# A change to a kernel

A Trainium2 kernel in Tile for eight cores. Each change is traced through the code before it is run; then its result is given, and at the end why.

## The inputs

From the reference program:

~~~python
kernel_name = 'mk_adj_preln_d4_adj_64_1af81e'
~~~

The reference program's inputs, by name, type and shape, before any split over the cores:

~~~text
x: bfloat16 [4096, 64]
adj: bfloat16 [4096, 4096]
L0_gnn_r: bfloat16 [1]
L0_gnn_w_att: bfloat16 [128, 1]
L0_gnn_b_att: bfloat16 [1]
L1_gnn_W: bfloat16 [128, 64]
L1_gnn_b: bfloat16 [64]
L2_gnn_W: bfloat16 [2, 128, 64]
L3_gnn_weight: bfloat16 [64, 64]
L3_gnn_bias: bfloat16 [64]
~~~

## The kernel

This version passes the check below.

~~~python
import contextlib
import concourse.bass as bass
from concourse import mybir
from concourse.masks import make_identity
F32 = mybir.dt.float32
BF = mybir.dt.bfloat16
I16 = mybir.dt.int16
ALU = mybir.AluOpType
AF = mybir.ActivationFunctionType
AX = mybir.AxisListType.X
GROUPS = [list(range(8))]
K = 84
BIG = 1.0e9
TMAX = 0.9999998807907104
ATMAX2 = 16.635532333438686
YMIN = 1.0e-7
FLOOR = 5.0e-8
PSC = 2.0 ** -20
def input_shard_spec():
    rows = (("core_a", "core_b", "hbm"), None)
    return {"adj": rows, "x": rows}
def kernel(tc, ins, outs):
    nc = tc.nc
    x, adj = ins["x"], ins["adj"]
    out = outs[0]
    V, A, G, PE = nc.vector, nc.scalar, nc.gpsimd, nc.tensor
    def load_table(set_id):
        A.add_instruction(mybir.InstLoadActFuncSet(
            name=nc.get_next_instruction_name(), engine=mybir.EngineType.Activation,
            ins=[], outs=[], act_func_set_id=set_id))
    with tc.sbuf_pool(name="cst", bufs=1) as cst, tc.sbuf_pool(name="wrk", bufs=2) as wrk, \
            contextlib.ExitStack() as es, \
            tc.manual_schedule(engines={mybir.EngineType.Activation, mybir.EngineType.PE}):
        stp = es.enter_context(tc.sbuf_pool(name="stp", bufs=1))
        def ct(shape, dt, name):
            return cst.tile(shape, dt, name=name)
        def bc(ap, n=4, d=64):
            return ap.unsqueeze(2).broadcast_to([128, n, d])
        xo = ct([128, 4, 64], BF, "xo")
        nc.sync.dma_start(out=xo[:], in_=x.rearrange("(s p) d -> p s d", p=128))
        rb = ct([128, 1], BF, "rb")
        nc.scalar.dma_start(out=rb[:], in_=ins["L0_gnn_r"][:].partition_broadcast(128))
        wat = ct([128, 128], BF, "wat")
        nc.scalar.dma_start(out=wat[:], in_=ins["L0_gnn_w_att"][:, 0].partition_broadcast(128))
        bb = ct([128, 1], BF, "bb")
        nc.sync.dma_start(out=bb[:], in_=ins["L0_gnn_b_att"][:].partition_broadcast(128))
        load_table(6)
        idn = ct([128, 128], BF, "idn")
        make_identity(nc, idn[:])
        epsv = ct([128, 1], F32, "epsv")
        V.memset(epsv[:], 1e-5)
        lnb = ct([128, 1], F32, "lnb")
        V.memset(lnb[:], 1.0e-25)
        def s4(name):
            return ct([128, 4], F32, name)
        def s1(name):
            return ct([128, 1], F32, name)
        rf = s1("rf")
        V.tensor_copy(out=rf[:], in_=rb[:])
        bf = s1("bf")
        V.tensor_copy(out=bf[:], in_=bb[:])
        c = s1("c")
        V.tensor_tensor(out=c[:], in0=rf[:], in1=rf[:], op=ALU.mult)
        V.reciprocal(out=c[:], in_=c[:])
        nc_ = s1("nc_")
        V.tensor_scalar(out=nc_[:], in0=c[:], scalar1=-1.0, scalar2=None, op0=ALU.mult)
        c2 = s1("c2")
        V.tensor_scalar(out=c2[:], in0=c[:], scalar1=2.0, scalar2=None, op0=ALU.mult)
        rabs = s1("rabs")
        V.scalar_tensor_tensor(out=rabs[:], in0=rf[:], scalar=-1.0, in1=rf[:], op0=ALU.mult, op1=ALU.max)
        sc = s1("sc")
        V.reciprocal(out=sc[:], in_=rabs[:])
        lsc = s1("lsc")
        A.activation(out=lsc[:], in_=sc[:], func=AF.Ln)
        nlsc = s1("nlsc")
        V.tensor_scalar(out=nlsc[:], in0=lsc[:], scalar1=-1.0, scalar2=None, op0=ALU.mult)
        lmx = s1("lmx")
        V.tensor_scalar(out=lmx[:], in0=rabs[:], scalar1=1.0 - 0.004, scalar2=None, op0=ALU.mult)
        A.activation(out=lmx[:], in_=lmx[:], func=AF.Ln)
        JT = ct([128, 8, 512], BF, "JT")
        V.memset(JT[:], 0.0)
        IT = ct([128, 4, 512], BF, "IT")
        V.memset(IT[:], 0.0)
        jn = stp.tile([128, 4, K], BF, name="jn")
        G.memset(jn[:], 0.0)
        G.memset(jn[:, :, 76:79], 1.0)
        gn32 = ct([128, 4, 34], F32, "gn")
        G.memset(gn32[:], 0.0)
        gn = gn32[:].bitcast(BF)
        IN = stp.tile([128, 4, 4, K], BF, name="IN")
        G.memset(IN[:], 0.0)
        G.memset(IN[:, 3, :, 81:84], 1.0)
        sm = s4("sm")
        V.tensor_reduce(out=sm[:], in_=xo[:], axis=AX, op=ALU.add)
        V.tensor_scalar(out=sm[:], in0=sm[:], scalar1=-1.0 / 64, scalar2=None, op0=ALU.mult)
        xc = stp.tile([128, 4, 64], F32, name="xc")
        V.tensor_tensor(out=xc[:], in0=xo[:], in1=bc(sm[:]), op=ALU.add)
        sq = stp.tile([128, 4, 64], F32, name="sq")
        V.tensor_tensor(out=sq[:], in0=xc[:], in1=xc[:], op=ALU.mult)
        s2 = s4("s2")
        V.tensor_reduce(out=s2[:], in_=sq[:], axis=AX, op=ALU.add)
        A.activation(out=s2[:], in_=s2[:], func=AF.Ln, scale=1.0 / 64, bias=epsv[:])
        rstd = s4("rstd")
        A.activation(out=rstd[:], in_=s2[:], func=AF.Exp, scale=-0.5)
        h = gn[:, :, 0:64]
        V.scalar_tensor_tensor(out=h, in0=xc[:], scalar=0.0, in1=bc(rstd[:]), op0=ALU.max, op1=ALU.mult)
        V.tensor_tensor(out=sq[:], in0=h, in1=h, op=ALU.mult)
        ybb = ct([128, 4, 3], F32, "ybb")
        y2 = ybb[:, :, 0]
        V.tensor_reduce(out=ybb[:, :, 0:1], in_=sq[:], axis=AX, op=ALU.add)
        G.tensor_copy(out=jn[:, :, 0:64], in_=h)
        ly = s4("ly")
        V.tensor_scalar(out=ly[:], in0=y2, scalar1=1e-15, scalar2=None, op0=ALU.max)
        A.activation(out=ly[:], in_=ly[:], func=AF.Ln)
        nn = s4("nn")
        A.activation(out=nn[:], in_=ly[:], func=AF.Exp, scale=0.5)
        tau = s4("tau")
        A.activation(out=tau[:], in_=ly[:], func=AF.Exp, scale=-0.5)
        bj = s4("bj")
        V.tensor_scalar(out=bj[:], in0=y2, scalar1=nc_[:], scalar2=1.0, op0=ALU.mult, op1=ALU.add)
        sgn = ct([128, 4, 2], F32, "sgn")
        pos, neg = sgn[:, :, 0], sgn[:, :, 1]
        V.tensor_scalar(out=pos, in0=bj[:], scalar1=0.0, scalar2=None, op0=ALU.is_ge)
        V.tensor_scalar(out=neg, in0=bj[:], scalar1=0.0, scalar2=None, op0=ALU.is_lt)
        babs = s4("babs")
        V.scalar_tensor_tensor(out=babs[:], in0=bj[:], scalar=-1.0, in1=bj[:], op0=ALU.mult, op1=ALU.max)
        V.tensor_scalar(out=babs[:], in0=babs[:], scalar1=FLOOR, scalar2=None, op0=ALU.max)
        V.tensor_scalar(out=nn[:], in0=nn[:], scalar1=sc[:], scalar2=TMAX, op0=ALU.mult, op1=ALU.min)
        lp = s4("lp")
        A.activation(out=lp[:], in_=nn[:], func=AF.Ln, bias=1.0)
        lm = s4("lm")
        A.activation(out=lm[:], in_=nn[:], func=AF.Ln, scale=-1.0, bias=1.0)
        load_table(2)
        rbabs = gn32[:, :, 33]
        V.reciprocal(out=rbabs, in_=babs[:])
        g1 = s4("g1")
        V.tensor_scalar(out=g1[:], in0=y2, scalar1=c[:], scalar2=1.0, op0=ALU.mult, op1=ALU.add)
        V.tensor_copy(out=gn[:, :, 64], in_=g1[:])
        V.tensor_tensor(out=gn[:, :, 65], in0=g1[:], in1=gn[:, :, 64], op=ALU.subtract)
        pr = stp.tile([128, 2, 4, 64], BF, name="pr")
        lr = ct([128, 2, 4], F32, "lr")
        for a in range(2):
            V.tensor_tensor(out=pr[:, a], in0=h, in1=wat[:, 64 * a:64 * a + 64].unsqueeze(1).broadcast_to([128, 4, 64]), op=ALU.mult)
        V.tensor_reduce(out=lr[:], in_=pr[:], axis=AX, op=ALU.add)
        V.tensor_tensor(out=ybb[:, :, 1:3], in0=sgn[:], in1=bc(babs[:], 4, 2), op=ALU.mult)
        def split3(E, src, dst, cols, n, tag):
            a, m, l = cols
            r = ct([128, 4, n], F32, "sp" + tag)
            E.tensor_copy(out=dst[:, :, a:a + n], in_=src)
            E.tensor_tensor(out=r[:], in0=src, in1=dst[:, :, a:a + n], op=ALU.subtract)
            E.tensor_copy(out=dst[:, :, m:m + n], in_=r[:])
            E.tensor_tensor(out=dst[:, :, l:l + n], in0=r[:], in1=dst[:, :, m:m + n], op=ALU.subtract)
        split3(V, ybb[:], jn, (64, 67, 70), 3, "y")
        V.tensor_copy(out=jn[:, :, 73:75], in_=jn[:, :, 64:65].broadcast_to([128, 4, 2]))
        V.tensor_copy(out=jn[:, :, 75:76], in_=jn[:, :, 67:68])
        V.tensor_copy(out=jn[:, :, 79:81], in_=sgn[:])
        V.tensor_tensor(out=lp[:], in0=lp[:], in1=lm[:], op=ALU.subtract)
        V.tensor_scalar(out=lp[:], in0=lp[:], scalar1=rabs[:], scalar2=0.5, op0=ALU.mult, op1=ALU.mult)
        V.tensor_tensor(out=tau[:], in0=tau[:], in1=lp[:], op=ALU.mult)
        V.tensor_tensor(out=lr[:], in0=lr[:], in1=tau[:].unsqueeze(1).broadcast_to([128, 2, 4]), op=ALU.mult)
        split3(V, lr[:, 1, :].unsqueeze(2), jn, (81, 82, 83), 1, "r")
        jt = stp.tile([K, 512], BF, name="jt")
        GN32 = ct([128, 8, 4, 34], F32, "GN")
        GN = GN32[:].bitcast(BF)
        adjT = ct([128, 32, 512], BF, "adjT")
        with tc.psum_pool(name="pst", bufs=1) as pst:
            pt = pst.tile([K, 4, 128], BF, name="pt")
            for s in range(4):
                PE.transpose(pt[:, s, :], jn[:, s, :], idn[:])
            V.tensor_copy(out=jt[:], in_=pt[:].rearrange("p a b -> p (a b)"))
            with tc.collective(replica_groups=GROUPS, shared_outs=[GN32[:], JT[0:K]], sems=2) as cc:
                rg, ra = cc.sems
                cc.remote_dma_broadcast_einops(GN32[:].rearrange("p r s f -> p r (s f)"), gn32[:].rearrange("p s f -> p (s f)"),
                                               remote_sem=rg, repeat="R p f -> S p R f")
                cc.remote_dma_broadcast_einops(JT[0:K], jt[:], remote_sem=ra, repeat="R p f -> S p R f")
                cc.wait_inc(rg, 16, acquire=[GN32[:]])
                cc.wait_inc(ra, 16, acquire=[JT[0:K]])
            G.tensor_tensor(out=jt[0:1, 0:8], in0=GN[0:1, :, 0, 0], in1=JT[0:1, :, 0], op=ALU.add)
            G.tensor_copy(out=gn[0:1, 0, 0:1], in_=jn[0:1, 0, 0:1])
            G.tensor_tensor(out=adjT[0:1, 0:32:4, 0], in0=jt[0:1, 0:8], in1=gn[0:1, 0, 0:1].broadcast_to([1, 8]), op=ALU.add)
            for q in range(8):
                nc.sync.dma_start_transpose(out=adjT[:, 4 * q:4 * q + 4, :], in_=adj[:, 512 * q:512 * q + 512])
            lown = s4("lown")
            V.tensor_scalar(out=lown[:], in0=lr[:, 0, :], scalar1=bf[:], scalar2=None, op0=ALU.add)
            split3(V, lown[:].unsqueeze(2), IN[:, 3, :, :], (76, 77, 78), 1, "l")
            kap = s4("kap")
            V.tensor_scalar(out=kap[:], in0=rbabs, scalar1=c[:], scalar2=None, op0=ALU.mult)
            km2 = s4("km2")
            V.tensor_scalar(out=km2[:], in0=kap[:], scalar1=-2.0, scalar2=None, op0=ALU.mult)
            hs = stp.tile([128, 4, 64], F32, name="hs")
            V.tensor_tensor(out=hs[:], in0=jn[:, :, 0:64], in1=bc(km2[:]), op=ALU.mult)
            V.tensor_copy(out=IN[:, 0, :, 0:64], in_=hs[:])
            V.tensor_tensor(out=IN[:, 1, :, 0:64], in0=hs[:], in1=IN[:, 0, :, 0:64], op=ALU.subtract)
            split3(V, kap[:].unsqueeze(2), IN[:, 0, :, :], (64, 73, 74), 1, "k")
            V.tensor_copy(out=IN[:, 0, :, 67:68], in_=IN[:, 0, :, 64:65])
            V.tensor_copy(out=IN[:, 0, :, 70:71], in_=IN[:, 0, :, 64:65])
            V.tensor_copy(out=IN[:, 0, :, 75:76], in_=IN[:, 0, :, 73:74])
            kx = s4("kx")
            V.tensor_tensor(out=kx[:], in0=kap[:], in1=y2, op=ALU.mult)
            split3(V, kx[:].unsqueeze(2), IN[:, 0, :, :], (76, 77, 78), 1, "x")
            V.tensor_scalar(out=IN[:, 0, :, 65:72:3], in0=neg.unsqueeze(2).broadcast_to([128, 4, 3]), scalar1=-1.0, scalar2=None, op0=ALU.mult)
            V.tensor_scalar(out=IN[:, 0, :, 66:73:3], in0=pos.unsqueeze(2).broadcast_to([128, 4, 3]), scalar1=-1.0, scalar2=None, op0=ALU.mult)
            V.tensor_scalar(out=IN[:, 2, :, 79], in0=neg, scalar1=BIG, scalar2=None, op0=ALU.mult)
            V.tensor_scalar(out=IN[:, 2, :, 80], in0=pos, scalar1=BIG, scalar2=None, op0=ALU.mult)
            for q in (3, 0, 1, 2):
                pi = pst.tile([K, 4, 128], BF, name="pi%d" % q)
                for s in range(4):
                    PE.transpose(pi[:, s, :], IN[:, q, s, :], idn[:])
                A.activation(out=IT[0:K, q, :], in_=pi[:].rearrange("p a b -> p (a b)"), func=AF.Copy)
        idn2 = ct([128, 128], BF, "idn2")
        G.tensor_scalar(out=idn2[:], in0=idn[:], scalar1=2.0, scalar2=None, op0=ALU.mult)
        onec = ct([128, 1], BF, "onec")
        G.memset(onec[:], 1.0)
        tri = ct([128, 128], BF, "tri")
        car = ct([128, 32], BF, "car")
        wbias = ct([128, 1], F32, "wbias")
        G.memset(wbias[:], 12800.0 - 32768.0)
        G.memset(tri[:], 0.0)
        G.affine_select(out=tri[:], in_=tri[:], compare_op=ALU.is_ge, fill=-128.0, base=0, pattern=[[1, 128]], channel_multiplier=-1)
        G.affine_select(out=tri[:], in_=tri[:], compare_op=ALU.not_equal, fill=32768.0, base=0, pattern=[[1, 128]], channel_multiplier=-1)
        G.memset(car[:], 0.0)
        G.affine_select(out=car[0:32, :], in_=car[0:32, :], compare_op=ALU.is_ge, fill=-128.0, base=0, pattern=[[1, 32]], channel_multiplier=-1)
        w1 = ct([64, 2, 64], BF, "w1")
        nc.scalar.dma_start(out=w1[:], in_=ins["L1_gnn_W"].rearrange("(a d) f -> d a f", a=2))
        w2 = ct([64, 2, 2, 64], BF, "w2")
        nc.scalar.dma_start(out=w2[:], in_=ins["L2_gnn_W"].rearrange("h (a d) f -> d h a f", a=2))
        w3 = ct([64, 64], BF, "w3")
        nc.scalar.dma_start(out=w3[:], in_=ins["L3_gnn_weight"][:, :])
        b1b = ct([128, 64], BF, "b1b")
        nc.scalar.dma_start(out=b1b[:], in_=ins["L1_gnn_b"][:].partition_broadcast(128))
        b3b = ct([128, 64], BF, "b3b")
        nc.scalar.dma_start(out=b3b[:], in_=ins["L3_gnn_bias"][:].partition_broadcast(128))
        es.close()
        lat = es.enter_context(tc.sbuf_pool(name="lat", bufs=1))
        bpool = lat
        B = lat.tile([128, 32, 512], BF, name="B")
        NQ = 16
        NN = 5
        MV = (4, 8, 12)
        SP = range(3, 15)
        WP = (6, 8, 10, 12)
        blk_es = contextlib.ExitStack()
        blk = blk_es.enter_context(tc.sbuf_pool(name="blk", bufs=3))
        blw = blk_es.enter_context(tc.sbuf_pool(name="blw", bufs=NQ))
        v = ct([128, 4, 66], F32, "v")
        with tc.manual_schedule(engines={mybir.EngineType.DVE, mybir.EngineType.Pool}), \
                tc.psum_pool(name="psv", bufs=1) as psv:
            va = psv.tile([128, 4, 128], F32, name="va")
            st = [dict() for _ in range(NQ)]
            def rs_of(q, u):
                t = 2 * q + u
                return t // 4, t % 4
            def jts(q, u):
                r, s = rs_of(q, u)
                return JT[:, r, 128 * s:128 * s + 128]
            def rbs(q, u):
                r, s = rs_of(q, u)
                return GN32[:, r, s, 33:34]
            def Bq(q):
                return B[:, 2 * q:2 * q + 2, :].rearrange("p a b -> p (a b)")
            def sigma_pe(q):
                px = psx_.tile([128, 2, 512], F32, name="px")
                for u in range(2):
                    PE.matmul(px[:, u, :], jts(q, u), IT[:, 3, :], start=True, stop=True)
                st[q]["px"] = px
            def sigma(q):
                A.activation(out=Bq(q), in_=st[q]["px"][:].rearrange("p a b -> p (a b)"), func=AF.Sigmoid)
            def mask(q, E):
                E.tensor_tensor(out=Bq(q), in0=Bq(q), in1=adjT[:, 2 * q:2 * q + 2, :].rearrange("p a b -> p (a b)"), op=ALU.mult)
            def dist_pe(q):
                st[q]["pu"] = []
                for u in range(2):
                    pu = psu.tile([128, 512], F32, name="pu")
                    PE.matmul(pu[:], jts(q, u), IT[:, 0, :], start=True, stop=False)
                    PE.matmul(pu[:], jts(q, u), IT[:, 1, :], start=False, stop=True)
                    st[q]["pu"].append(pu)
            def dist(q, act, mid=lambda: None):
                wb = blw.tile([128, 1024], BF, name="wb")
                D = blw.tile([128, 1024], BF, name="D")
                for u in range(2):
                    pu = st[q]["pu"][u]
                    sl = slice(512 * u, 512 * u + 512)
                    if u in act:
                        A.activation(out=wb[:, sl], in_=pu[:], func=AF.Abs, scale=rbs(q, u))
                    else:
                        V.tensor_scalar(out=wb[:, sl], in0=pu[:], scalar1=rbs(q, u), scalar2=0.0, op0=ALU.mult, op1=ALU.max)
                mid()
                V.tensor_scalar(out=D[:], in0=wb[:], scalar1=1.0, scalar2=PSC, op0=ALU.add, op1=ALU.mult)
                st[q].update(wb=wb, D=D)
            def dist2(q):
                V.tensor_tensor(out=st[q]["D"][:], in0=st[q]["D"][:], in1=st[q]["wb"][:], op=ALU.mult)
            def rootd(q):
                Y = blk.tile([128, 1024], BF, name="Y", bufs=5)
                A.activation(out=Y[:], in_=st[q]["D"][:], func=AF.Abs_reciprocal_sqrt, scale=PSC, bias=lnb[:])
                st[q]["Y"] = Y
            def prod(q):
                P = st[q]["D"]
                V.tensor_tensor(out=P[:], in0=P[:], in1=st[q]["Y"][:], op=ALU.mult)
            def times_b(q, E):
                E.tensor_tensor(out=Bq(q), in0=st[q]["Y"][:], in1=Bq(q), op=ALU.mult)
            def ysum(q, E):
                wb = st[q]["wb"]
                E.tensor_tensor(out=wb[:], in0=wb[:], in1=st[q]["D"][:], op=ALU.add)
                st[q]["ys"] = True
            def zsum(q):
                P = st[q]["D"]
                pz = psz.tile([128, 2, 512], F32, name="pz")
                wb = st[q]["wb"]
                parts = [wb] if "ys" in st[q] else [wb, P]
                for u in range(2):
                    for n, a in enumerate(parts):
                        PE.matmul(pz[:, u, :], idn2[:], a[:, 512 * u:512 * u + 512], start=(n == 0), stop=False)
                    PE.matmul(pz[:, u, :], jts(q, u), IT[:, 2, :], start=False, stop=True)
                st[q]["pz"] = pz
            def logz(q):
                Lg = blk.tile([128, 1024], BF, name="Lg", bufs=7)
                A.activation(out=Lg[:], in_=st[q]["pz"][:].rearrange("p a b -> p (a b)"), func=AF.Ln, bias=1.0)
                st[q]["Lg"] = Lg
            def clamp(q):
                Lg = st[q]["Lg"]
                for u in range(2):
                    sl = slice(512 * u, 512 * u + 512)
                    V.tensor_scalar(out=Lg[:, sl], in0=Lg[:, sl], scalar1=ATMAX2, scalar2=rbs(q, u), op0=ALU.min, op1=ALU.mult)
            def weigh(q, E):
                E.tensor_tensor(out=st[q]["Lg"][:], in0=st[q]["Lg"][:], in1=Bq(q), op=ALU.mult)
            def agg(q):
                W = st[q]["Lg"]
                for u in range(2):
                    t = 2 * q + u
                    for s in range(4):
                        PE.matmul(va[:, s, 0:66], W[:, 512 * u + 128 * s:512 * u + 128 * s + 128], GN[:, t // 4, t % 4, 0:66],
                                  start=(t == 0 and s == 0), stop=(t == 31), skip_group_check=True)
            def nonzero(q):
                V.tensor_scalar(out=Bq(q), in0=adjT[:, 2 * q:2 * q + 2, :].rearrange("p a b -> p (a b)"), scalar1=0.0, scalar2=None, op0=ALU.not_equal)
            with tc.psum_pool(name="psu", bufs=3) as psu, tc.psum_pool(name="psx_", bufs=2) as psx_:
                dist_pe(0)
                sigma_pe(0)
                sigma_pe(1)
                for q in range(NQ):
                    sigma(q)
                    dist(q, (0, 1) if q % 4 == 1 else (0,), (lambda: dist2(q - 1)) if q else (lambda: None))
                    if q + 1 < NQ:
                        dist_pe(q + 1)
                    if q + 2 < NQ:
                        sigma_pe(q + 2)
                    if q - 1 in MV:
                        mask(q - 1, V)
                    if q not in MV:
                        mask(q, G)
                dist2(NQ - 1)
                if NQ - 1 in MV:
                    mask(NQ - 1, V)
            load_table(15)
            with tc.psum_pool(name="psz", bufs=3) as psz:
                for q in range(NQ):
                    rootd(q)
                    prod(q)
                    if q < 3:
                        zsum(q)
                    times_b(q, V)
                    if q in SP:
                        ysum(q, G)
                load_table(6)
                for k in range(NQ + 5):
                    if k < NQ:
                        logz(k)
                    if 0 <= k - 1 < NQ:
                        clamp(k - 1)
                        weigh(k - 1, G if k - 1 in WP else V)
                    if 0 <= k - 4 < NN:
                        nonzero(k - 4)
                    if k + 3 < NQ:
                        zsum(k + 3)
                    if 0 <= k - 4 < NQ:
                        agg(k - 4)
            V.tensor_scalar(out=v[:], in0=va[:, :, 0:66], scalar1=PSC, scalar2=None, op0=ALU.mult)
        blk_es.close()
        late = es.enter_context(tc.sbuf_pool(name="late", bufs=1))
        Wt = B
        pa = es.enter_context(tc.psum_pool(name="pa", bufs=1))
        psx = es.enter_context(tc.psum_pool(name="psx", bufs=3))
        cT = ct([128, 512], BF, "cT")
        G.memset(cT[:], 0.0)
        cnt = ct([128, 4, 32], BF, "cnt")
        def counts():
            for q in range(NN, NQ):
                nonzero(q)
            vc = psx.tile([128, 4, 32], F32, name="pw")
            for t in range(32):
                for s in range(4):
                    PE.matmul(vc[:, s, t:t + 1], B[:, t, 128 * s:128 * s + 128], onec[:], start=(t == 0 and s == 0), stop=(t == 31), skip_group_check=True)
            V.tensor_copy(out=cnt[:], in_=vc[:])
            pc = psx.tile([32, 4, 128], BF, name="pw")
            for s in range(4):
                PE.transpose(pc[:, s, :], cnt[:, s, :], idn[:])
            A.activation(out=cT[0:32, :], in_=pc[:].rearrange("p a b -> p (a b)"), func=AF.Copy)
        wnext = [0]
        def weights(n):
            for t in range(wnext[0], min(32, wnext[0] + n)):
                pw = psx.tile([128, 512], F32, name="pw")
                PE.matmul(pw[:], tri[:], Wt[:, t, :], start=True, stop=False)
                PE.matmul(pw[:], car[:, t:t + 1].broadcast_to([128, 128]), cT[:], start=False, stop=True)
                A.activation(out=Wt[:, t, :].bitcast(I16), in_=pw[:], func=AF.Relu, bias=wbias[:])
            wnext[0] = min(32, wnext[0] + n)
        def big(name, dt=F32):
            return wrk.tile([128, 4, 64], dt, name=name)
        def w4(name):
            return wrk.tile([128, 4], F32, name=name)
        def rowsum(dst, a, b):
            t = big("rs")
            V.tensor_tensor(out=t[:], in0=a, in1=b, op=ALU.mult)
            V.tensor_reduce(out=dst, in_=t[:], axis=AX, op=ALU.add)
        def powr(dst, src, e, scale=1.0, bias=0.0):
            t = w4("lnt")
            A.activation(out=t[:], in_=src, func=AF.Ln, scale=scale, bias=bias)
            A.activation(out=dst, in_=t[:], func=AF.Exp, scale=e)
        acl = s4("acl")
        V.tensor_scalar(out=acl[:], in0=bj[:], scalar1=1e-15, scalar2=None, op0=ALU.max)
        racl = s4("racl")
        V.reciprocal(out=racl[:], in_=acl[:])
        gi = s4("gi")
        V.scalar_tensor_tensor(out=gi[:], in0=acl[:], scalar=0.5, in1=rbabs, op0=ALU.mult, op1=ALU.mult)
        cB = s4("cB")
        V.tensor_tensor(out=cB[:], in0=bj[:], in1=gi[:], op=ALU.mult)
        cx2 = s4("cx2")
        V.tensor_scalar(out=cx2[:], in0=y2, scalar1=c[:], scalar2=None, op0=ALU.mult)
        sox = s4("sox")
        V.tensor_reduce(out=sox[:], in_=xo[:], axis=AX, op=ALU.add)
        hv = w4("hv")
        rowsum(hv[:], h, v[:, :, 0:64])
        sv = w4("sv")
        V.tensor_tensor(out=sv[:], in0=v[:, :, 64], in1=v[:, :, 65], op=ALU.add)
        t1 = big("t1")
        G.tensor_tensor(out=t1[:], in0=v[:, :, 0:64], in1=bc(cB[:]), op=ALU.mult)
        cA = w4("cA")
        V.scalar_tensor_tensor(out=cA[:], in0=hv[:], scalar=c2[:], in1=sv[:], op0=ALU.mult, op1=ALU.subtract)
        V.tensor_tensor(out=cA[:], in0=cA[:], in1=gi[:], op=ALU.mult)
        sup = big("sup")
        V.tensor_tensor(out=sup[:], in0=h, in1=bc(cA[:]), op=ALU.mult)
        V.tensor_tensor(out=sup[:], in0=sup[:], in1=t1[:], op=ALU.add)
        un2 = w4("un2")
        rowsum(un2[:], sup[:], sup[:])
        lu = w4("lu")
        V.tensor_scalar(out=lu[:], in0=un2[:], scalar1=1e-15, scalar2=None, op0=ALU.max)
        A.activation(out=lu[:], in_=lu[:], func=AF.Ln)
        un = w4("un")
        A.activation(out=un[:], in_=lu[:], func=AF.Exp, scale=0.5, bias=lsc[:])
        uinv = w4("uinv")
        A.activation(out=uinv[:], in_=lu[:], func=AF.Exp, scale=-0.5, bias=nlsc[:])
        hsu = w4("hsu")
        rowsum(hsu[:], h, sup[:])
        th = w4("th")
        V.tensor_tensor(out=th[:], in0=un[:], in1=racl[:], op=ALU.mult)
        V.tensor_scalar(out=th[:], in0=th[:], scalar1=40.0, scalar2=None, op0=ALU.min)
        A.activation(out=th[:], in_=th[:], func=AF.Exp, scale=2.0)
        V.tensor_scalar(out=un[:], in0=th[:], scalar1=1.0, scalar2=None, op0=ALU.add)
        V.reciprocal(out=un[:], in_=un[:])
        V.scalar_tensor_tensor(out=th[:], in0=th[:], scalar=-1.0, in1=un[:], op0=ALU.add, op1=ALU.mult)
        sf = w4("sf")
        V.tensor_tensor(out=sf[:], in0=th[:], in1=uinv[:], op=ALU.mult)
        n1 = w4("n1")
        V.scalar_tensor_tensor(out=n1[:], in0=hsu[:], scalar=c2[:], in1=sf[:], op0=ALU.mult, op1=ALU.mult)
        ys = w4("ys")
        V.tensor_tensor(out=ys[:], in0=un2[:], in1=sf[:], op=ALU.mult)
        V.scalar_tensor_tensor(out=ys[:], in0=ys[:], scalar=c[:], in1=sf[:], op0=ALU.mult, op1=ALU.mult)
        V.tensor_scalar(out=n1[:], in0=n1[:], scalar1=1.0, scalar2=None, op0=ALU.add)
        dn = w4("dn")
        V.tensor_tensor(out=dn[:], in0=cx2[:], in1=ys[:], op=ALU.mult)
        V.tensor_tensor(out=dn[:], in0=dn[:], in1=n1[:], op=ALU.add)
        V.tensor_scalar(out=dn[:], in0=dn[:], scalar1=1e-15, scalar2=None, op0=ALU.max)
        V.reciprocal(out=dn[:], in_=dn[:])
        V.tensor_tensor(out=n1[:], in0=n1[:], in1=ys[:], op=ALU.add)
        V.tensor_tensor(out=n1[:], in0=n1[:], in1=dn[:], op=ALU.mult)
        n2 = w4("n2")
        V.tensor_tensor(out=n2[:], in0=bj[:], in1=sf[:], op=ALU.mult)
        V.tensor_tensor(out=n2[:], in0=n2[:], in1=dn[:], op=ALU.mult)
        o0 = big("o0")
        t2 = big("t2")
        V.tensor_tensor(out=o0[:], in0=h, in1=bc(n1[:]), op=ALU.mult)
        V.tensor_tensor(out=t2[:], in0=sup[:], in1=bc(n2[:]), op=ALU.mult)
        V.tensor_tensor(out=o0[:], in0=o0[:], in1=t2[:], op=ALU.add)
        on = w4("on")
        rowsum(on[:], o0[:], o0[:])
        V.tensor_scalar(out=on[:], in0=on[:], scalar1=1e-15, scalar2=None, op0=ALU.max)
        A.activation(out=on[:], in_=on[:], func=AF.Ln)
        A.activation(out=on[:], in_=on[:], func=AF.Exp, scale=-0.5, bias=lmx[:])
        so = w4("so")
        V.tensor_reduce(out=so[:], in_=o0[:], axis=AX, op=ALU.add)
        V.tensor_scalar(out=on[:], in0=on[:], scalar1=1.0, scalar2=None, op0=ALU.min)
        xr = ct([128, 4, 64], F32, "xr")
        V.tensor_tensor(out=o0[:], in0=o0[:], in1=bc(on[:]), op=ALU.mult)
        V.tensor_tensor(out=xr[:], in0=o0[:], in1=xo[:], op=ALU.add)
        V.tensor_tensor(out=so[:], in0=so[:], in1=on[:], op=ALU.mult)
        V.tensor_tensor(out=so[:], in0=so[:], in1=sox[:], op=ALU.add)
        ev = [[late.tile([128, 8, 2, 66 if i == 0 else 64], BF, name="ev%d%d" % (i, k)) for k in range(2)] for i in range(2)]
        evf = late.tile([128, 8, 2, 2, 64], BF, name="evf")
        if True:
            def stats(src, total=None):
                m = w4("lnm")
                if total is None:
                    V.tensor_reduce(out=m[:], in_=src, axis=AX, op=ALU.add)
                V.tensor_scalar(out=m[:], in0=m[:] if total is None else total, scalar1=-1.0 / 64, scalar2=None, op0=ALU.mult)
                xcb = big("xcb", BF)
                V.tensor_tensor(out=xcb[:], in0=src, in1=bc(m[:]), op=ALU.add)
                va_ = w4("lnv")
                rowsum(va_[:], xcb[:], xcb[:])
                rs = w4("lnr")
                powr(rs[:], va_[:], -0.5, scale=1.0 / 64, bias=epsv[:])
                return xcb, rs
            def transposed(hb, relu):
                ph = pa.tile([64, 4, 128], BF, name="ph")
                for s in range(4):
                    PE.transpose(ph[:, s, :], hb[:, s, :], idn[:])
                hT = wrk.tile([64, 4, 128], BF, name="hT")
                if relu:
                    V.tensor_scalar(out=hT[:], in0=ph[:], scalar1=0.0, scalar2=None, op0=ALU.max)
                else:
                    V.tensor_copy(out=hT[:], in_=ph[:])
                return hT
            def project(hT, w, n):
                py = pa.tile([128, 4, n], F32, name="py", padded_shape=[128, 4, 128])
                for s in range(4):
                    PE.matmul(py[:, s, :], hT[:, s, :], w, start=True, stop=True, skip_group_check=True)
                return py
            def evac(dst, src, rs):
                if rs is None:
                    V.tensor_copy(out=dst, in_=src)
                else:
                    V.tensor_tensor(out=dst, in0=src, in1=bc(rs[:]), op=ALU.mult)
            def gather(bufs, mine, n):
                with tc.collective(replica_groups=GROUPS, shared_outs=[bufs[0][:], bufs[1][:]], sems=2) as cc:
                    for k in range(2):
                        cc.remote_dma_broadcast_einops(bufs[k][:].rearrange("p r s f -> p r (s f)"),
                                                       mine[:, 2 * k:2 * k + 2, :].rearrange("p s f -> p (s f)"),
                                                       remote_sem=cc.sems[k], repeat="R p f -> S p R f")
                    for k in range(2):
                        cc.wait_inc(cc.sems[k], 16, acquire=[bufs[k][:]])
            def aggregate(bufs, adjm, own, n):
                pz = pa.tile([128, 4, n], F32, name="pz", padded_shape=[128, 4, 128])
                first = True
                if own is not None:
                    for s in range(4):
                        PE.matmul(pz[:, s, :], idn[:], own[:, s, :], start=first, stop=False, skip_group_check=True)
                        first = False
                for k in range(2):
                    for r in range(8):
                        for a in range(2):
                            t = 4 * r + 2 * k + a
                            for s in range(4):
                                PE.matmul(pz[:, s, :], adjm[:, t, 128 * s:128 * s + 128], bufs[k][:, r, a, :],
                                          start=first, stop=(k == 1 and r == 7 and a == 1), skip_group_check=True)
                                first = False
                return pz
            xcb, rs = stats(xr[:], so[:])
            hT = transposed(xcb, True)
            py = project(hT, w1[:].rearrange("d a f -> d (a f)"), 128)
            mine = wrk.tile([128, 4, 66], BF, name="mine1")
            G.memset(mine[:, :, 64:66], 1.0)
            evac(mine[:, :, 0:64], py[:, :, 64:128], rs)
            gather(ev[0], mine, 66)
            counts()
            weights(4)
            c1 = big("c1")
            V.tensor_tensor(out=c1[:], in0=py[:, :, 0:64], in1=bc(rs[:]), op=ALU.mult)
            V.tensor_tensor(out=c1[:], in0=c1[:], in1=b1b[:].unsqueeze(1).broadcast_to([128, 4, 64]), op=ALU.add)
            pz = aggregate(ev[0], adjT, mine, 66)
            weights(8)
            deg = w4("deg")
            V.tensor_scalar(out=deg[:], in0=pz[:, :, 64], scalar1=1.0, scalar2=None, op0=ALU.max)
            V.reciprocal(out=deg[:], in_=deg[:])
            z = big("z")
            V.tensor_tensor(out=z[:], in0=pz[:, :, 0:64], in1=bc(deg[:]), op=ALU.mult)
            V.tensor_tensor(out=z[:], in0=z[:], in1=c1[:], op=ALU.add)
            V.tensor_scalar(out=z[:], in0=z[:], scalar1=0.0, scalar2=None, op0=ALU.max)
            zn = w4("zn")
            rowsum(zn[:], z[:], z[:])
            V.tensor_scalar(out=zn[:], in0=zn[:], scalar1=1e-24, scalar2=None, op0=ALU.max)
            powr(zn[:], zn[:], -0.5)
            V.tensor_tensor(out=z[:], in0=z[:], in1=bc(zn[:]), op=ALU.mult)
            V.tensor_tensor(out=xr[:], in0=xr[:], in1=z[:], op=ALU.add)
            xcb, rs = stats(xr[:])
            load_table(0)
            hT = transposed(xcb, True)
            for hop in range(2):
                py = project(hT, w2[:, hop, :, :].rearrange("d a f -> d (a f)"), 128)
                mine = big("mine", BF)
                evac(mine[:], py[:, :, 0:64], rs if hop == 0 else None)
                gather(ev[1], mine, 64)
                weights(4)
                own = big("own", BF)
                evac(own[:], py[:, :, 64:128], rs if hop == 0 else None)
                pz = aggregate(ev[1], adjT, own, 64)
                if hop == 0:
                    hb = big("hb", BF)
                    A.activation(out=hb[:], in_=pz[:], func=AF.Tanh)
                    hT = transposed(hb, False)
                else:
                    A.activation(out=z[:], in_=pz[:], func=AF.Tanh)
                    load_table(6)
            V.tensor_tensor(out=xr[:], in0=xr[:], in1=z[:], op=ALU.add)
            weights(4)
            xcb, rs = stats(xr[:])
            hT = transposed(xcb, True)
            py = project(hT, w3[:, :], 64)
            mine = big("mine", BF)
            evac(mine[:], py[:], rs)
            gather(ev[1], mine, 64)
            V.tensor_tensor(out=xr[:], in0=xr[:], in1=b3b[:].unsqueeze(1).broadcast_to([128, 4, 64]), op=ALU.add)
            weights(32)
            pz = aggregate(ev[1], Wt, None, 64)
            fin = wrk.tile([128, 4, 64], BF, name="fin")
            V.scalar_tensor_tensor(out=fin[:], in0=pz[:], scalar=float(2 ** 27), in1=xr[:], op0=ALU.mult, op1=ALU.add)
            with tc.collective(replica_groups=GROUPS, shared_outs=[evf[:]], sems=1) as cc:
                (recv,) = cc.sems
                cc.remote_dma_broadcast_einops(evf[:].rearrange("p r a s f -> p r (a s f)"), fin[:].rearrange("p a b -> p (a b)"),
                                               remote_sem=recv, repeat="R p f -> S p R f")
                cc.wait_inc(recv, 16, acquire=[evf[:]])
            nc.sync.dma_start(out=out[:, :].rearrange("(r s p) d -> p r s d", s=4, p=128),
                              in_=evf[:].rearrange("p r a s d -> p r (a s) d"))
~~~

## The check

Each version is built for the chip and then run in the instruction-level simulator with its race detector on. The run must end, and the outputs must be finite and agree with the reference within bounds. A version can fail by a data race, a semaphore race, a deadlock, NaN or inf, wrong values, a read of memory that it has not written, or a refusal by the build. The simulator fills memory that was never written with NaN and refuses most reads of bytes that still belong to an earlier tile. Tile gives a tile its slot at its first write; tiles of one tag take their slots in the order in which the code first writes them, while other ready work may be reordered; a deadlock over slots is found when the kernel is built. The race detector takes semaphore waits and drains, with what follows from them, as order. Queue order serves between TensorE's matmuls and transposes, except in the row-tile case below; on another engine it does not order a compute instruction's write after an earlier compute instruction's read, whatever the distance. It also counts as data races, when nothing orders them, two engines on one PSUM bank and 32-partition quadrant, reads included; two matmuls from different row tiles of one tiling mode into one bank and quadrant; and two Pool instructions in which different Q7 cores both read or both write the same 16 partitions, the cores being counted from each operand's start partition. A wait on an engine's compute instruction covers its earlier compute instructions. Most reads of SBUF or PSUM bytes last written under another tensor's name are refused, padding included.

## Change 1, to the kernel above

~~~diff
--- before.py
+++ after.py
@@ -230,6 +230,23 @@
         nc.scalar.dma_start(out=b1b[:], in_=ins["L1_gnn_b"][:].partition_broadcast(128))
         b3b = ct([128, 64], BF, "b3b")
         nc.scalar.dma_start(out=b3b[:], in_=ins["L3_gnn_bias"][:].partition_broadcast(128))
+        acl = s4("acl")
+        V.tensor_scalar(out=acl[:], in0=bj[:], scalar1=1e-15, scalar2=None, op0=ALU.max)
+        racl = s4("racl")
+        V.reciprocal(out=racl[:], in_=acl[:])
+        gi = s4("gi")
+        V.scalar_tensor_tensor(out=gi[:], in0=acl[:], scalar=0.5, in1=rbabs, op0=ALU.mult, op1=ALU.mult)
+        cB = s4("cB")
+        V.tensor_tensor(out=cB[:], in0=bj[:], in1=gi[:], op=ALU.mult)
+        cBB = s4("cBB")
+        V.tensor_tensor(out=cBB[:], in0=cB[:], in1=cB[:], op=ALU.mult)
+        cx2 = s4("cx2")
+        V.tensor_scalar(out=cx2[:], in0=y2, scalar1=c[:], scalar2=None, op0=ALU.mult)
+        sox = s4("sox")
+        V.tensor_scalar(out=sox[:], in0=sm[:], scalar1=1.0, scalar2=None, op0=ALU.mult)
+        shm = s4("shm")
+        V.tensor_reduce(out=shm[:], in_=h, axis=AX, op=ALU.add)
+        V.tensor_scalar(out=shm[:], in0=shm[:], scalar1=-1.0 / 64, scalar2=None, op0=ALU.mult)
         es.close()
         lat = es.enter_context(tc.sbuf_pool(name="lat", bufs=1))
         bpool = lat
@@ -381,11 +398,7 @@
         psx = es.enter_context(tc.psum_pool(name="psx", bufs=3))
         cT = ct([128, 512], BF, "cT")
         G.memset(cT[:], 0.0)
-        cnt = ct([128, 4, 32], BF, "cnt")
         def counts():
-            for q in range(NN, NQ):
-                nonzero(q)
-            vc = psx.tile([128, 4, 32], F32, name="pw")
             for t in range(32):
                 for s in range(4):
                     PE.matmul(vc[:, s, t:t + 1], B[:, t, 128 * s:128 * s + 128], onec[:], start=(t == 0 and s == 0), stop=(t == 31), skip_group_check=True)
@@ -402,6 +415,8 @@
                 PE.matmul(pw[:], car[:, t:t + 1].broadcast_to([128, 128]), cT[:], start=False, stop=True)
                 A.activation(out=Wt[:, t, :].bitcast(I16), in_=pw[:], func=AF.Relu, bias=wbias[:])
             wnext[0] = min(32, wnext[0] + n)
+        cnt = ct([128, 4, 32], BF, "cnt")
+        vc = pa.tile([128, 4, 32], F32, name="vc")
         def big(name, dt=F32):
             return wrk.tile([128, 4, 64], dt, name=name)
         def w4(name):
@@ -414,84 +429,99 @@
             t = w4("lnt")
             A.activation(out=t[:], in_=src, func=AF.Ln, scale=scale, bias=bias)
             A.activation(out=dst, in_=t[:], func=AF.Exp, scale=e)
-        acl = s4("acl")
-        V.tensor_scalar(out=acl[:], in0=bj[:], scalar1=1e-15, scalar2=None, op0=ALU.max)
-        racl = s4("racl")
-        V.reciprocal(out=racl[:], in_=acl[:])
-        gi = s4("gi")
-        V.scalar_tensor_tensor(out=gi[:], in0=acl[:], scalar=0.5, in1=rbabs, op0=ALU.mult, op1=ALU.mult)
-        cB = s4("cB")
-        V.tensor_tensor(out=cB[:], in0=bj[:], in1=gi[:], op=ALU.mult)
-        cx2 = s4("cx2")
-        V.tensor_scalar(out=cx2[:], in0=y2, scalar1=c[:], scalar2=None, op0=ALU.mult)
-        sox = s4("sox")
-        V.tensor_reduce(out=sox[:], in_=xo[:], axis=AX, op=ALU.add)
-        hv = w4("hv")
-        rowsum(hv[:], h, v[:, :, 0:64])
-        sv = w4("sv")
-        V.tensor_tensor(out=sv[:], in0=v[:, :, 64], in1=v[:, :, 65], op=ALU.add)
-        t1 = big("t1")
-        G.tensor_tensor(out=t1[:], in0=v[:, :, 0:64], in1=bc(cB[:]), op=ALU.mult)
-        cA = w4("cA")
-        V.scalar_tensor_tensor(out=cA[:], in0=hv[:], scalar=c2[:], in1=sv[:], op0=ALU.mult, op1=ALU.subtract)
-        V.tensor_tensor(out=cA[:], in0=cA[:], in1=gi[:], op=ALU.mult)
-        sup = big("sup")
-        V.tensor_tensor(out=sup[:], in0=h, in1=bc(cA[:]), op=ALU.mult)
-        V.tensor_tensor(out=sup[:], in0=sup[:], in1=t1[:], op=ALU.add)
-        un2 = w4("un2")
-        rowsum(un2[:], sup[:], sup[:])
-        lu = w4("lu")
-        V.tensor_scalar(out=lu[:], in0=un2[:], scalar1=1e-15, scalar2=None, op0=ALU.max)
-        A.activation(out=lu[:], in_=lu[:], func=AF.Ln)
-        un = w4("un")
-        A.activation(out=un[:], in_=lu[:], func=AF.Exp, scale=0.5, bias=lsc[:])
-        uinv = w4("uinv")
-        A.activation(out=uinv[:], in_=lu[:], func=AF.Exp, scale=-0.5, bias=nlsc[:])
-        hsu = w4("hsu")
-        rowsum(hsu[:], h, sup[:])
-        th = w4("th")
-        V.tensor_tensor(out=th[:], in0=un[:], in1=racl[:], op=ALU.mult)
-        V.tensor_scalar(out=th[:], in0=th[:], scalar1=40.0, scalar2=None, op0=ALU.min)
-        A.activation(out=th[:], in_=th[:], func=AF.Exp, scale=2.0)
-        V.tensor_scalar(out=un[:], in0=th[:], scalar1=1.0, scalar2=None, op0=ALU.add)
-        V.reciprocal(out=un[:], in_=un[:])
-        V.scalar_tensor_tensor(out=th[:], in0=th[:], scalar=-1.0, in1=un[:], op0=ALU.add, op1=ALU.mult)
-        sf = w4("sf")
-        V.tensor_tensor(out=sf[:], in0=th[:], in1=uinv[:], op=ALU.mult)
-        n1 = w4("n1")
-        V.scalar_tensor_tensor(out=n1[:], in0=hsu[:], scalar=c2[:], in1=sf[:], op0=ALU.mult, op1=ALU.mult)
-        ys = w4("ys")
-        V.tensor_tensor(out=ys[:], in0=un2[:], in1=sf[:], op=ALU.mult)
-        V.scalar_tensor_tensor(out=ys[:], in0=ys[:], scalar=c[:], in1=sf[:], op0=ALU.mult, op1=ALU.mult)
-        V.tensor_scalar(out=n1[:], in0=n1[:], scalar1=1.0, scalar2=None, op0=ALU.add)
-        dn = w4("dn")
-        V.tensor_tensor(out=dn[:], in0=cx2[:], in1=ys[:], op=ALU.mult)
-        V.tensor_tensor(out=dn[:], in0=dn[:], in1=n1[:], op=ALU.add)
-        V.tensor_scalar(out=dn[:], in0=dn[:], scalar1=1e-15, scalar2=None, op0=ALU.max)
-        V.reciprocal(out=dn[:], in_=dn[:])
-        V.tensor_tensor(out=n1[:], in0=n1[:], in1=ys[:], op=ALU.add)
-        V.tensor_tensor(out=n1[:], in0=n1[:], in1=dn[:], op=ALU.mult)
-        n2 = w4("n2")
-        V.tensor_tensor(out=n2[:], in0=bj[:], in1=sf[:], op=ALU.mult)
-        V.tensor_tensor(out=n2[:], in0=n2[:], in1=dn[:], op=ALU.mult)
-        o0 = big("o0")
-        t2 = big("t2")
-        V.tensor_tensor(out=o0[:], in0=h, in1=bc(n1[:]), op=ALU.mult)
-        V.tensor_tensor(out=t2[:], in0=sup[:], in1=bc(n2[:]), op=ALU.mult)
-        V.tensor_tensor(out=o0[:], in0=o0[:], in1=t2[:], op=ALU.add)
-        on = w4("on")
-        rowsum(on[:], o0[:], o0[:])
-        V.tensor_scalar(out=on[:], in0=on[:], scalar1=1e-15, scalar2=None, op0=ALU.max)
-        A.activation(out=on[:], in_=on[:], func=AF.Ln)
-        A.activation(out=on[:], in_=on[:], func=AF.Exp, scale=-0.5, bias=lmx[:])
-        so = w4("so")
-        V.tensor_reduce(out=so[:], in_=o0[:], axis=AX, op=ALU.add)
-        V.tensor_scalar(out=on[:], in0=on[:], scalar1=1.0, scalar2=None, op0=ALU.min)
         xr = ct([128, 4, 64], F32, "xr")
-        V.tensor_tensor(out=o0[:], in0=o0[:], in1=bc(on[:]), op=ALU.mult)
-        V.tensor_tensor(out=xr[:], in0=o0[:], in1=xo[:], op=ALU.add)
-        V.tensor_tensor(out=so[:], in0=so[:], in1=on[:], op=ALU.mult)
-        V.tensor_tensor(out=so[:], in0=so[:], in1=sox[:], op=ALU.add)
+        xcb0 = ct([128, 4, 64], BF, "xcb0")
+        rs0 = w4("rs0")
+        with tc.manual_schedule(engines={mybir.EngineType.DVE, mybir.EngineType.Pool}):
+            names = "sv e cA p r_ hsu q_ un2 lu un uinv th d rd hc u2 ta n2a a1 ys d1 nn dn kk N m1 m2 al be so on".split()
+            S = {n: s4("x_" + n)[:] for n in names}
+            def tt(o, a, b, op=ALU.mult, E=V):
+                E.tensor_tensor(out=o, in0=a, in1=b, op=op)
+            def ts(o, a, k, op, k2=None, op2=None):
+                V.tensor_scalar(out=o, in0=a, scalar1=k, scalar2=k2, op0=op, **({} if op2 is None else dict(op1=op2)))
+            vv = v[:, :, 0:64]
+            sq2 = wrk.tile([128, 2, 4, 64], F32, name="sq2")
+            dots = wrk.tile([128, 2, 4], F32, name="dots")
+            vsum = w4("vsum")
+            hv, qv = dots[:, 0], dots[:, 1]
+            tt(sq2[:, 1], vv, vv, E=G)
+            tt(sq2[:, 0], h, vv)
+            tt(S["sv"], v[:, :, 64], v[:, :, 65], ALU.add)
+            V.tensor_reduce(out=dots[:, 0:1], in_=sq2[:, 0:1], axis=AX, op=ALU.add)
+            V.tensor_reduce(out=dots[:, 1:2], in_=sq2[:, 1:2], axis=AX, op=ALU.add)
+            V.scalar_tensor_tensor(out=S["e"], in0=hv, scalar=c2[:], in1=S["sv"], op0=ALU.mult, op1=ALU.subtract)
+            tt(S["r_"], cB[:], hv)
+            tt(S["cA"], S["e"], gi[:])
+            tt(S["q_"], cBB[:], qv)
+            tt(S["p"], S["cA"], y2)
+            V.tensor_reduce(out=vsum[:], in_=vv, axis=AX, op=ALU.add)
+            tt(S["hsu"], S["p"], S["r_"], ALU.add)
+            tt(S["un2"], S["hsu"], S["r_"], ALU.add)
+            tt(S["un2"], S["un2"], S["cA"])
+            tt(S["un2"], S["un2"], S["q_"], ALU.add)
+            ts(S["lu"], S["un2"], 1e-15, ALU.max)
+            A.activation(out=S["lu"], in_=S["lu"], func=AF.Ln)
+            A.activation(out=S["un"], in_=S["lu"], func=AF.Exp, scale=0.5, bias=lsc[:])
+            A.activation(out=S["uinv"], in_=S["lu"], func=AF.Exp, scale=-0.5, bias=nlsc[:])
+            ts(S["hc"], S["hsu"], c2[:], ALU.mult)
+            ts(S["u2"], S["un2"], c[:], ALU.mult)
+            nonzero(NN)
+            tt(S["th"], S["un"], racl[:])
+            ts(S["th"], S["th"], 20.0, ALU.min)
+            A.activation(out=S["th"], in_=S["th"], func=AF.Exp, scale=2.0)
+            nonzero(NN + 1)
+            ts(S["d"], S["th"], 1.0, ALU.add)
+            V.scalar_tensor_tensor(out=S["uinv"], in0=S["th"], scalar=-1.0, in1=S["uinv"], op0=ALU.add, op1=ALU.mult)
+            V.reciprocal(out=S["d"], in_=S["d"])
+            sf = S["un"]
+            tt(sf, S["uinv"], S["d"])
+            tt(S["ta"], S["u2"], sf)
+            tt(S["a1"], S["hc"], sf)
+            tt(S["n2a"], bj[:], sf)
+            tt(S["ys"], S["ta"], sf)
+            ts(S["a1"], S["a1"], 1.0, ALU.add)
+            tt(S["be"], S["n2a"], cB[:])
+            tt(S["d1"], cx2[:], S["ys"])
+            tt(S["nn"], S["a1"], S["ys"], ALU.add)
+            tt(S["kk"], S["n2a"], S["hsu"])
+            tt(S["dn"], S["d1"], S["a1"], ALU.add)
+            tt(S["m1"], S["nn"], y2)
+            tt(S["m2"], S["n2a"], S["un2"])
+            ts(S["dn"], S["dn"], 1e-15, ALU.max)
+            V.scalar_tensor_tensor(out=S["m1"], in0=S["kk"], scalar=2.0, in1=S["m1"], op0=ALU.mult, op1=ALU.add)
+            tt(S["m2"], S["m2"], S["n2a"])
+            V.reciprocal(out=S["rd"], in_=S["dn"])
+            tt(S["m1"], S["m1"], S["nn"])
+            tt(S["al"], S["n2a"], S["cA"])
+            tt(S["be"], S["be"], S["rd"])
+            tt(S["N"], S["m1"], S["m2"], ALU.add)
+            tt(S["al"], S["al"], S["nn"], ALU.add)
+            tt(S["N"], S["N"], S["rd"])
+            tt(S["al"], S["al"], S["rd"])
+            tt(S["N"], S["N"], S["rd"])
+            ts(S["on"], S["N"], 1e-15, ALU.max)
+            A.activation(out=S["on"], in_=S["on"], func=AF.Ln)
+            A.activation(out=S["on"], in_=S["on"], func=AF.Exp, scale=-0.5, bias=lmx[:])
+            tt(S["so"], S["al"], shm[:])
+            V.scalar_tensor_tensor(out=S["e"], in0=vsum[:], scalar=-1.0 / 64, in1=S["be"], op0=ALU.mult, op1=ALU.mult)
+            nonzero(NN + 2)
+            tt(S["so"], S["so"], S["e"], ALU.add)
+            V.scalar_tensor_tensor(out=S["be"], in0=S["on"], scalar=1.0, in1=S["be"], op0=ALU.min, op1=ALU.mult)
+            V.scalar_tensor_tensor(out=S["al"], in0=S["on"], scalar=1.0, in1=S["al"], op0=ALU.min, op1=ALU.mult)
+            V.scalar_tensor_tensor(out=S["so"], in0=S["on"], scalar=1.0, in1=S["so"], op0=ALU.min, op1=ALU.mult)
+            t1 = big("t1")
+            t2 = big("t2")
+            tt(t2[:], vv, bc(S["be"]), E=G)
+            tt(t1[:], h, bc(S["al"]))
+            tt(S["so"], S["so"], sox[:], ALU.add)
+            tt(t1[:], t1[:], xo[:], ALU.add)
+            tt(xr[:], t1[:], t2[:], ALU.add)
+            tt(xcb0[:], xr[:], bc(S["so"]), ALU.add)
+            sq0 = big("sq0")
+            tt(sq0[:], xcb0[:], xcb0[:])
+            V.tensor_reduce(out=rs0[:], in_=sq0[:], axis=AX, op=ALU.add)
+            A.activation(out=rs0[:], in_=rs0[:], func=AF.Ln, scale=1.0 / 64, bias=epsv[:])
+            A.activation(out=rs0[:], in_=rs0[:], func=AF.Exp, scale=-0.5)
         ev = [[late.tile([128, 8, 2, 66 if i == 0 else 64], BF, name="ev%d%d" % (i, k)) for k in range(2)] for i in range(2)]
         evf = late.tile([128, 8, 2, 2, 64], BF, name="evf")
         if True:
@@ -551,19 +581,20 @@
                                           start=first, stop=(k == 1 and r == 7 and a == 1), skip_group_check=True)
                                 first = False
                 return pz
-            xcb, rs = stats(xr[:], so[:])
-            hT = transposed(xcb, True)
+            rs = rs0
+            hT = transposed(xcb0, True)
             py = project(hT, w1[:].rearrange("d a f -> d (a f)"), 128)
             mine = wrk.tile([128, 4, 66], BF, name="mine1")
             G.memset(mine[:, :, 64:66], 1.0)
             evac(mine[:, :, 0:64], py[:, :, 64:128], rs)
             gather(ev[0], mine, 66)
-            counts()
-            weights(4)
+            for q in range(NN + 3, NQ):
+                nonzero(q)
             c1 = big("c1")
             V.tensor_tensor(out=c1[:], in0=py[:, :, 0:64], in1=bc(rs[:]), op=ALU.mult)
             V.tensor_tensor(out=c1[:], in0=c1[:], in1=b1b[:].unsqueeze(1).broadcast_to([128, 4, 64]), op=ALU.add)
             pz = aggregate(ev[0], adjT, mine, 66)
+            counts()
             weights(8)
             deg = w4("deg")
             V.tensor_scalar(out=deg[:], in0=pz[:, :, 64], scalar1=1.0, scalar2=None, op0=ALU.max)
@@ -576,6 +607,7 @@
             rowsum(zn[:], z[:], z[:])
             V.tensor_scalar(out=zn[:], in0=zn[:], scalar1=1e-24, scalar2=None, op0=ALU.max)
             powr(zn[:], zn[:], -0.5)
+            weights(3)
             V.tensor_tensor(out=z[:], in0=z[:], in1=bc(zn[:]), op=ALU.mult)
             V.tensor_tensor(out=xr[:], in0=xr[:], in1=z[:], op=ALU.add)
             xcb, rs = stats(xr[:])
~~~

### Trace

1. Hunks in order.
 - Before `es.close()`: six per-row tiles move earlier (`acl`, `racl`, `gi`, `cB`, `cx2`, `sox`). `cBB` and `shm` are new. `sox` is now built from `sm`.
 - `counts()` loses its `nonzero` loop and its `pw` allocation. `cnt` moves, and `vc` becomes a tile of `pa`.
 - The midpoint block is rewritten with scalar expansions: 31 `S` tiles, `sq2`, `dots`, `vsum`, `t1`, `t2`, `sq0`, `xcb0`, `rs0`. It sits under manual order for DVE and Pool, with `nonzero(5)`, `(6)` and `(7)` inside.
 - Layer 1 uses `xcb0` and `rs0`. `nonzero(8..15)` comes after the first gather, `counts()` after the first `aggregate`, and `weights(4)` goes.
 - `weights(3)` is inserted after `powr(zn...)`.

2. Moved reads. `bj`, `rbabs`, `y2`, `c` and `sm` are all `cst` tiles (or views of them), written well above the new place, and none is in `stp`, which `es.close()` ends. `h` is a view of `gn32`, also `cst`. The one late write to it, `G.tensor_copy(out=gn[0:1, 0, 0:1], in_=jn[0:1, 0, 0:1])`, restores a value copied from `h`, so `shm` reads the same number. `acl` has its writer above each reader. Nothing is read unwritten here.

3. Is `sox` now wrong? It was sum(xo) and is now `sm*1.0`. `sm` was scaled in place by `-1.0 / 64`, so `sox` = -mean(xo). The consumer changed too: there is no `stats(xr, so)` scaling any more, and `xcb0 = xr + so` adds `so` directly. `shm` is -sum(h)/64, and `S["e"]` is -vsum/64·be. Before `on` is applied, `so` = al·shm + e; then it is multiplied by min(on,1) and `sox` is added. That is -mean(xr), the right sign and scale.

4. Algebra. Formerly sup = cA·h + cB·v.
 - h·sup = cA·y2 + cB·hv, which is `p + r_`.
 - |sup|² = cA(cA·y2 + 2cB·hv) + cB²·qv. The code forms (hsu + r_)·cA + q_, with `q_ = cBB*qv`. Equal.
 - `a1` = c2·hsu·sf + 1, and `ys` = c·un2·sf². `d1 + a1` is the old denominator, and `nn` = a1 + ys the old numerator.
 - o0 = rd[(nn + n2a·cA)h + n2a·cB·v], matching `al` and `be`.
 - |o0|² = rd²[nn²·y2 + 2nn·n2a·hsu + n2a²·un2]. `m1` = (2kk + nn·y2)·nn, and `m2` = n2a·un2·n2a. Equal.

5. Reused names. `sf = S["un"]` is overwritten after `th` has read `un`. `S["uinv"]` becomes (E-1)·uinv, and times 1/(E+1) gives tanh·uinv, as before. `S["e"]` is rewritten only after `cA` has read it. `names` contains every key used, including `d`, `rd`, `d1` and `hc`.

6. Can values overflow or become NaN? The clamp 20 gives exp(40) ≈ 2.4e17, where tanh is 1 in fp32. For bj < 0: `acl` = 1e-15, cB about 1e-15, `cBB` about 1e-30, inside fp32 range. `un2` may come out slightly negative by cancellation, but `lu` is clamped to 1e-15 and `N` is clamped before its Ln. `S["dn"]` is clamped before the reciprocal. The expansion loses some relative accuracy when sup is much smaller than its two terms. All of it is fp32 while the outputs are built from bf16 data, so this is a residual risk rather than a fault.

7. Shapes and engines. `sq2[:, 1]` is [128,4,64]. `dots[:, 0:1]` is [128,1,4] against `sq2[:, 0:1]` at [128,1,4,64] reduced on X. `hv = dots[:, 0]` is [128,4]. The Pool ops read `v` and `S["be"]`, both SBUF, and write `sq2` and `t2`, also SBUF. No Pool operand is in PSUM, and all start at partition 0, so core shares match.

8. PSUM. `pa` holds ph, py, pz and now vc, one bank each: 4. `psx` has one tag `pw` with 3 buffers: 3. 7 of 8 banks, since `psv` and `psz` are closed. `vc` has its own bank, so `start=(t == 0 and s == 0)` clears no other group's bits. The Trainium skill's PSUM page says a `first_mm` clears only its own bank. Each (s,t) column is written once.

9. SBUF at the widest point (cst + wrk + B + blk + blw), padding each tile to 32 bytes.
 - cst: JT 8192, IT 4096, GN 4352, adjT 32768, others about 9728, of which S is 31×32 = 992; sum 59136.
 - wrk per slot: t1, t2, sq0, rs, c1, z at 1024 each = 6144; sq2 2048; xcb, mine, own, hb, fin 2560; mine1 544; hT 1024; small 288; sum 12608, doubled 25216.
 - B 32768; Y 5×2048 and Lg 7×2048 = 24576; blw 16×2×2048 = 65536.
 - Total 207232 against about 208 KiB. It fits by about 5600 bytes.

10. B and Wt. Is some tile of B missed or converted early? q = 0..4 is done in the log loop, 5, 6, 7 in the new block, and `range(8, 16)` after the gather: all 16. `weigh(q)`, the last reader of the old values, precedes in program order and Tile tracks that. `counts()` reads t = 0..31 before `weights(8)`, the first in-place write, so PE reads 0/1 masks. Tile orders the ACT write of `Wt[:, t, :]` after those reads through the same tile. The calls run 8, 3, 4, 4, 4, then 32 capped: 8, 11, 15, 19, 23, 32. All are converted before the final `aggregate(ev[1], Wt...)`.

11. Does the new PE order wait in a ring? PE runs aggregate, counts' matmuls, pc transposes, then weights. The matmuls need `nonzero(8..15)` on DVE, which need only adjT and earlier readers. `cnt` needs vc, the transposes need `cnt`, and ACT writes cT. `pw` slots are freed by ACT evacuations in the same order. `deg` needs pz, finished before counts. No edge points back.

12. Tables and closures. Set 6 is loaded before `logz`, and the new block uses only Ln and Exp; `weights(3)` adds Relu, which the skill places in every set. The stats after it use Ln/Exp before `load_table(0)`. `counts` refers to `vc` and `cnt`, assigned before the call. No later line uses a removed `sup`, `so`, `hv` or `th`.

13. Same-engine reuse in the block (for instance `be`, `so`, `al` in place, `on` shared with ACT) is all named tiles whose accesses Tile tracks. `rs0` has a single write chain, read by `evac` and `c1`. `t2` by Pool is read by DVE's `tt(xr[:], t1[:], t2[:], ALU.add)`, a tracked cross-engine dependency.

14. Weighing: no certain fault was met. The riskiest point is the expanded `un2` and `N` in place of direct sums of squares; fp32 and the two clamps close it except for heavy cancellation. The riskiest access is the later `counts()` against the in-place weights, closed by `counts()` standing directly before `weights(8)`. The forecast is a pass, with wrong values as the main alternative.

Verdict before the run: it passes the check (chance of passing: 83 in 100).

### Result

The version passed the check.

## Why change 1 passed

A near version produced NaN or inf:

~~~text
concourse.bass_interp.WorkerFailure: Worker process crashed during simulation: 1 (exit code 1), 2 (exit code 1), 3 (exit code 1), 4 (exit code 1), 5 (exit code 1), 6 (exit code 1), 7 (exit code 1), 8 (exit code 1)
Worker 1 raised bass_rust.NonfiniteError: x_uinv_1072 has 512 nonfinite elements, 100%
(The other workers' errors are in this exception's `raised`, and on stderr.)
~~~

From that version to this one:

~~~diff
--- before.py
+++ after.py
@@ -468,5 +468,5 @@
             nonzero(NN)
             tt(S["th"], S["un"], racl[:])
-            ts(S["th"], S["th"], 40.0, ALU.min)
+            ts(S["th"], S["th"], 20.0, ALU.min)
             A.activation(out=S["th"], in_=S["th"], func=AF.Exp, scale=2.0)
             nonzero(NN + 1)
~~~

The place most easily broken is the reordered tanh. The old code formed `(th-1)·un`, with `un` already the reciprocal of E+1, and multiplied by `uinv` last. The new code multiplies first: `V.scalar_tensor_tensor(out=S["uinv"], in0=S["th"], scalar=-1.0, in1=S["uinv"], op0=ALU.add, op1=ALU.mult)`, and the factor `S["d"]` comes only afterwards, so the product must fit fp32 (about 3.4e38).

`S["lu"]` is clamped at 1e-15, so `uinv` can reach about 3.2e7·|r|. With the 40 clamp, E is exp(80), about 5.5e34. That is finite, but any `uinv` above about 6e3 gives infinity. With 20, E is exp(40), about 2.4e17, and the product is at most about 7.4e24·|r|. The later division gives the same result, since tanh(20) is 1 in fp32.

The near version's message fits: `x_uinv_1072` has all 512 elements (128×4) nonfinite, and neither `x_th` nor `x_un` is named. Likely every row has `bj` below zero: `acl` is then 1e-15, `un2` falls to the floor and `racl` sends `th` to the clamp. The only differing line is `ts(S["th"], S["th"], 20.0, ALU.min)`. In the kernel before the change, dividing first made 40 safe. The rule is fp32 range, read from the code and confirmed by the message.

On a chip. No chip run of this version is shown, and a pass in the simulator leaves that open.

The trace in hindsight. The forecast was right, but the decisive product was not traced. Step 6 came nearest: "The clamp 20 gives exp(40) ≈ 2.4e17" is true, yet the step does not multiply E by `uinv`, and step 5 notes the new order without asking for its size. Step 6's "cB about 1e-15, `cBB` about 1e-30" is rough: 0.5·1e-15 gives 5e-16 in magnitude and 2.5e-31 squared, still in range. Step 14 calls "the expanded `un2` and `N`" the riskiest point; the near run shows it was the E·`uinv` product, closed by the clamp at 20 rather than the two clamps it names. The pass settles the doubt about cancellation for these inputs. Recounted and sound: 31 `S` tiles, 7 PSUM banks, about 5600 bytes spare, and the `weights` sequence 8, 11, 15, 19, 23, 32.

To carry over. When a rewrite moves a multiplication ahead of the division that used to bound it, multiply the largest values that the clamps still allow and compare with the fp32 limit; a clamp that was safe for the exponential alone may not be safe for its product.
